# A change to a kernel

A Trainium2 kernel in Tile for eight cores. Each change is traced through the code before it is run; then its result is given, and at the end why.

## The inputs

From the reference program:

~~~python
kernel_name = 'mk_prb_d1_jaxref_r4_de97dd'
_drawn_inputs = setup_float32
def setup_float32(seed: int=0):
    np.random.seed(seed)
    _w = jnp.asarray
    def _L0_attn_setup():
        import jax, jax.numpy as jnp
        import numpy as np
        D_IN = 256
        D_OUT = 256
        key = jax.random.key(0)
        kx, kq, kk, kv = jax.random.split(key, 4)
        B, S = (4, 512)
        scale = 1.0 / np.sqrt(D_IN)
        return {'x': jax.random.normal(kx, (B, S, D_IN), dtype=jnp.float32), 'Wq': jax.random.normal(kq, (D_IN, D_OUT), dtype=jnp.float32) * scale, 'Wk': jax.random.normal(kk, (D_IN, D_OUT), dtype=jnp.float32) * scale, 'Wv': jax.random.normal(kv, (D_IN, D_OUT), dtype=jnp.float32) * scale}
    _L0_attn_in = _L0_attn_setup()
    def _L0_ffn_setup():
        import jax, jax.numpy as jnp
        import numpy as np
        DMODEL = 256
        N_EXPERTS = 16
        EXPERT_SIZE = 64
        K = 4
        key = jax.random.key(0)
        k1, k2, k3, k4 = jax.random.split(key, 4)
        std_sel = 1.0 / np.sqrt(DMODEL)
        std_val = 1.0 / np.sqrt(N_EXPERTS * EXPERT_SIZE)
        return {'x': jax.random.normal(k1, (4, 512, DMODEL), dtype=jnp.float32), 'expert_sel': jax.random.normal(k2, (N_EXPERTS, DMODEL), dtype=jnp.float32) * std_sel, 'keys': jax.random.normal(k3, (N_EXPERTS, DMODEL, EXPERT_SIZE), dtype=jnp.float32) * std_sel, 'values': jax.random.normal(k4, (N_EXPERTS, EXPERT_SIZE, DMODEL), dtype=jnp.float32) * std_val, 'route_scale': jnp.ones((1,), dtype=jnp.float32)}
    _L0_ffn_in = _L0_ffn_setup()
    _d = {'L0_attn_x': _L0_attn_in['x'], 'L0_attn_Wq': _L0_attn_in['Wq'], 'L0_attn_Wk': _L0_attn_in['Wk'], 'L0_attn_Wv': _L0_attn_in['Wv'], 'L0_ffn_expert_sel': _L0_ffn_in['expert_sel'], 'L0_ffn_keys': _L0_ffn_in['keys'], 'L0_ffn_values': _L0_ffn_in['values'], 'L0_ffn_route_scale': _L0_ffn_in['route_scale']}
    _x0 = _d['L0_attn_x']
    _d['L0_attn_x'] = jax.random.normal(jax.random.fold_in(jax.random.key(0), 1), (16, 1024, 256), dtype=_x0.dtype)
    del _x0
    return _d
def setup_float32(seed=0):
    import zlib
    import numpy as np
    out = dict(_drawn_inputs(seed))
    spreads = {}
    factors = {}
    for name, (base, spread) in spreads.items():
        noise = np.random.default_rng([zlib.crc32(name.encode()), seed]).standard_normal(out[name].shape)
        drawn = base * np.exp(spread * noise) if base else spread * noise
        out[name] = jnp.asarray(drawn.astype(out[name].dtype))
    for name, factor in factors.items():
        out[name] = (out[name] * factor).astype(out[name].dtype)
    return out
def setup_inputs():
    return {k: jnp.asarray(v).astype(jnp.bfloat16) for k, v in setup_float32(0).items()}
~~~

## The kernel

This version passes the check below.

~~~python
import concourse.bass as bass
import concourse.tile as tile
from concourse import mybir
from concourse.libnrt import (
    PhysicalAddress,
    get_dma_mask_from_physical,
    logical_to_physical_core_id,
)
from concourse.masks import make_identity
BF = mybir.dt.bfloat16
F32 = mybir.dt.float32
I32 = mybir.dt.int32
ACT = mybir.ActivationFunctionType
OP = mybir.AluOpType
AX = mybir.AxisListType
ET = mybir.EngineType
P = 128
D = 256
S = 1024
NB = 2
NT = 16
NE = 16
EPS = 1e-5
SCALE = 1.0 / 16.0
SIGMA8_LIMIT = 4.2**8
CHUNKS = ((0, 4), (4, 4), (8, 4), (12, 2), (14, 1), (15, 1))
def input_shard_spec():
    return {"L0_attn_x": (("core_a", "core_b", "hbm"), None, None)}
def kernel(tc, ins, outs):
    nc = tc.nc
    x_in = ins["L0_attn_x"]
    out = outs[0]
    with (
        tc.sbuf_pool(name="recv", bufs=1) as rp,
        tc.sbuf_pool(name="const", bufs=1) as cp,
        tc.sbuf_pool(name="main", bufs=1) as mp,
        tc.sbuf_pool(name="work", bufs=2) as wp,
        tc.tile_pool(name="dram", bufs=1, space=bass.MemoryType.DRAM) as dp,
        tc.psum_pool(name="ps", bufs=1) as pp,
    ):
        recv = [
            rp.tile([P, 7, nt, D], BF, name=f"recv{c}")
            for c, (_, nt) in enumerate(CHUNKS)
        ]
        ychunk = [
            rp.tile([P, nt, D], BF, name=f"y{c}") for c, (_, nt) in enumerate(CHUNKS)
        ]
        with tc.collective(
            replica_groups=[list(range(8))],
            shared_outs=[r[:] for r in recv],
            sems=len(CHUNKS),
        ) as cc:
            body(tc, nc, ins, x_in, out, cp, mp, wp, dp, pp, recv, ychunk, cc)
def body(tc, nc, ins, x_in, out, cp, mp, wp, dp, pp, recv, ychunk, cc):
    def bank(tag, bufs, shape=(P, 512), dtype=F32, name=None):
        return pp.tile(list(shape), dtype, tag=tag, bufs=bufs, name=name or f"ps_{tag}")
    wq = cp.tile([P, 2, D], BF, name="wq")
    wk = cp.tile([P, 2, D], BF, name="wk")
    wv = cp.tile([P, 2, D], BF, name="wv")
    xs = mp.tile([P, NT, D], BF, name="xs")
    ksb = cp.tile([P, 2, NE, 64], BF, name="ksb")
    vsb = cp.tile([P, 8, D], BF, name="vsb")
    sel = cp.tile([NE, D], BF, name="sel")
    rsc = cp.tile([P, 1], BF, name="rsc")
    xr = x_in.rearrange("b (t p) d -> p (b t) d", p=P)
    nc.scalar.dma_start(out=wq[:], in_=ins["L0_attn_Wq"].rearrange("(k p) e -> p k e", p=P))
    nc.sync.dma_start(out=xs[:, 0:4, :], in_=xr[:, 0:4, :])
    nc.scalar.dma_start(out=wk[:], in_=ins["L0_attn_Wk"].rearrange("(k p) e -> p k e", p=P))
    nc.sync.dma_start(out=xs[:, 4:8, :], in_=xr[:, 4:8, :])
    nc.scalar.dma_start(out=sel[:], in_=ins["L0_ffn_expert_sel"][:, :])
    nc.scalar.dma_start(out=wv[:], in_=ins["L0_attn_Wv"].rearrange("(k p) e -> p k e", p=P))
    nc.sync.dma_start(out=xs[:, 8:12, :], in_=xr[:, 8:12, :])
    nc.sync.dma_start(out=xs[:, 12:16, :], in_=xr[:, 12:16, :])
    keys = ins["L0_ffn_keys"]
    for k in range(2):
        nc.sync.dma_start(
            out=ksb[:, k, :, :],
            in_=keys[:, k * P : (k + 1) * P, :].rearrange("e p h -> p e h"),
        )
    nc.sync.dma_start(
        out=vsb[:],
        in_=ins["L0_ffn_values"].rearrange("e h d -> (e h) d").rearrange("(k p) d -> p k d", p=P),
    )
    nc.sync.dma_start(out=rsc[:], in_=ins["L0_ffn_route_scale"][:].partition_broadcast(P))
    ident = cp.tile([P, P], BF, name="ident")
    make_identity(nc, ident[:])
    tri = cp.tile([P, P], BF, name="tri")
    nc.gpsimd.memset(tri[:], 1.0)
    nc.gpsimd.affine_select(
        out=tri[:], in_=tri[:], compare_op=OP.is_ge, fill=0.0, base=0,
        pattern=[[1, P]], channel_multiplier=-1,
    )
    negm = cp.tile([P, P], F32, name="negm")
    nc.gpsimd.memset(negm[:], 0.0)
    nc.gpsimd.affine_select(
        out=negm[:], in_=negm[:], compare_op=OP.is_ge, fill=-3.0e38, base=0,
        pattern=[[-1, P]], channel_multiplier=1,
    )
    epst = cp.tile([P, 1], F32, name="epst")
    nc.vector.memset(epst[:], EPS)
    ones = cp.tile([P, 1], F32, name="ones")
    nc.vector.memset(ones[:], 1.0)
    vaug = mp.tile([P, NT, 258], BF, name="vaug")
    nc.gpsimd.memset(vaug[:, :, 256:257], 1.0)
    wt = []
    for nm, w in (("q", wq), ("k", wk)):
        pt = bank("h", 2, (P, 2, D), BF, name=f"pt{nm}")
        for e in range(2):
            for k in range(2):
                nc.tensor.transpose(pt[:, e, k * P : (k + 1) * P], w[:, k, e * P : (e + 1) * P], ident[:])
        t = cp.tile([P, 2, D], BF, name=f"w{nm}T")
        nc.vector.tensor_copy(t[:], pt[:])
        wt.append(t)
    wqT, wkT = wt
    pa = bank("s", 3, (P, 2, D), name="pa")
    for k in range(2):
        for e in range(2):
            nc.tensor.matmul(pa[:, k, :], wqT[:, e, k * P : (k + 1) * P], wkT[:, e, :], start=e == 0, stop=e == 1)
    a_bf = cp.tile([P, 2, D], BF, name="a_bf")
    nc.scalar.copy(a_bf[:], pa[:])
    ac = cp.tile([P, 2, D], BF, name="ac")
    acol = cp.tile([P, 2], F32, name="acol")
    nc.vector.tensor_copy(acol[:], pa[:, :, 128])
    for k in range(2):
        nc.vector.tensor_scalar(ac[:, k, :], pa[:, k, :], acol[:, k : k + 1], None, OP.subtract)
    pselT = bank("h", 2, (P, 2, NE), BF, name="pselT")
    for k in range(2):
        nc.tensor.transpose(pselT[:, k, :], sel[:, k * P : (k + 1) * P], ident[:NE, :NE])
    selT = cp.tile([P, 2, NE], BF, name="selT")
    nc.vector.tensor_copy(selT[:], pselT[:])
    prev = a_bf
    for rnd in range(2):
        pb = bank("s", 3, (P, 2, D), name=f"pb{rnd}")
        for m in range(2):
            for k in range(2):
                nc.tensor.matmul(pb[:, m, :], prev[:, k, m * P : (m + 1) * P], prev[:, k, :], start=k == 0, stop=k == 1)
        if rnd == 0:
            prev = cp.tile([P, 2, D], BF, name="gram")
            nc.scalar.copy(prev[:], pb[:])
    junk = cp.tile([P, 2, D], BF, name="junk")
    ssq = cp.tile([P, 1], F32, name="ssq")
    nc.scalar.activation(junk[:], pb[:], ACT.Square, accum_out=ssq[:])
    pf = bank("f", 1, (P, 512), name="pf")
    nc.tensor.matmul(pf[0:1, 0:1], ssq[:], ones[:], start=True, stop=True)
    okf = cp.tile([1, 1], I32, name="okf")
    nc.vector.tensor_scalar(okf[:], pf[0:1, 0:1], SIGMA8_LIMIT, None, OP.is_le)
    xnT = mp.tile([P, 2, NT * P], BF, name="xnT")
    xk1 = mp.tile([P, NT * P], BF, name="xk1")
    zT = mp.tile([P, 2, NT * P], BF, name="zT")
    mv = mp.tile([P, NT, 2], F32, name="mv")
    rstd = mp.tile([P, NT], F32, name="rstd")
    nmr = mp.tile([P, NT], F32, name="nmr")
    lgp = None
    pr = []
    for g in range(4):
        t0 = 4 * g
        st = wp.tile([P, 4, 6], F32, name="st", tag="st")
        for i in range(4):
            nc.vector.bn_stats(st[:, i, :], xs[:, t0 + i, :])
            nc.vector.bn_aggr(mv[:, t0 + i, :], st[:, i, :])
        lnv = wp.tile([P, 4], F32, name="lnv", tag="lnv")
        nc.scalar.activation(lnv[:], mv[:, t0 : t0 + 4, 1], ACT.Ln, bias=epst[:])
        nc.scalar.activation(rstd[:, t0 : t0 + 4], lnv[:], ACT.Exp, scale=-0.5)
        nc.vector.scalar_tensor_tensor(
            nmr[:, t0 : t0 + 4], mv[:, t0 : t0 + 4, 0], -1.0, rstd[:, t0 : t0 + 4], OP.mult, OP.mult
        )
        xn = wp.tile([P, 4, D], BF, name="xn", tag="xn")
        for i in range(4):
            t = t0 + i
            eng = nc.vector if (g == 0 or i % 2 == 0) else nc.gpsimd
            eng.tensor_scalar(xn[:, i, :], xs[:, t, :], rstd[:, t : t + 1], nmr[:, t : t + 1], OP.mult, OP.add)
        pt = bank("h", 2, (P, 2, 512), BF, name="ptx")
        for i in range(4):
            for k in range(2):
                nc.tensor.transpose(pt[:, k, i * P : (i + 1) * P], xn[:, i, k * P : (k + 1) * P], ident[:])
        q0, q1 = t0 * P, (t0 + 4) * P
        nc.vector.tensor_copy(xnT[:, :, q0:q1], pt[:])
        nc.gpsimd.tensor_copy(xk1[:, q0:q1], xnT[:, 1, q0:q1])
        nc.gpsimd.memset(xk1[0:1, q0:q1], 1.0)
        for m in range(2):
            pz = bank("s", 3, name="pz")
            for k in range(2):
                nc.tensor.matmul(pz[:], ac[:, k, m * P : (m + 1) * P], xnT[:, k, q0:q1], start=k == 0, stop=k == 1)
            nc.scalar.copy(zT[:, m, q0:q1], pz[:])
        if g % 2 == 0:
            lgp = bank("o", 1, (P, 8, NE), name="lgp")
        for j in range(2):
            pv = bank("s", 3, (P, 2, D), name="pv")
            for i in range(2):
                t = t0 + 2 * j + i
                for k in range(2):
                    xT = xnT[:, k, t * P : (t + 1) * P]
                    nc.tensor.matmul(pv[:, i, :], xT, wv[:, k, :], start=k == 0, stop=k == 1)
                    nc.tensor.matmul(lgp[:, t % 8, :], xT, selT[:, k, :], start=k == 0, stop=k == 1)
            t = t0 + 2 * j
            nc.scalar.copy(vaug[:, t : t + 2, 0:D], pv[:])
        if g % 2 == 1:
            e = wp.tile([P, 8, NE], F32, name="sige", tag="sige")
            nc.scalar.activation(e[:], lgp[:], ACT.Exp, scale=-1.0)
            pr.append(e)
    gb = []
    gsb = mp.tile([P, 8, NT * P], BF, name="gsb")
    for b in range(NB):
        e = pr[b]
        p1 = wp.tile([P, 8, NE], F32, name="p1", tag="p1")
        nc.vector.tensor_scalar(p1[:], e[:], 1.0, None, OP.add)
        prob = wp.tile([P, 8, NE], F32, name="prob", tag="prob")
        nc.vector.reciprocal(prob[:], p1[:])
        top = wp.tile([P, 8, 8], F32, name="top", tag="top")
        rest = wp.tile([P, 8, NE], F32, name="rest", tag="rest")
        for t in range(8):
            nc.vector.max(top[:, t, :], prob[:, t, :])
        ssum = wp.tile([P, 8], F32, name="ssum", tag="ssum")
        nc.vector.tensor_reduce(ssum[:], top[:, :, 0:4], AX.X, OP.add)
        nc.vector.memset(top[:, :, 4:8], -1.0)
        for t in range(8):
            nc.vector.match_replace(rest[:, t, :], top[:, t, :], prob[:, t, :], 0.0)
        nc.vector.tensor_scalar(ssum[:], ssum[:], 1e-9, None, OP.max)
        rs = wp.tile([P, 8], F32, name="rs", tag="rs")
        nc.vector.reciprocal(rs[:], ssum[:])
        nc.vector.tensor_scalar(rs[:], rs[:], rsc[:], None, OP.mult)
        nc.vector.tensor_tensor(prob[:], prob[:], rest[:], OP.subtract)
        gt = wp.tile([P, NE, 8], BF, name="gt", tag="gt")
        nc.vector.tensor_tensor(
            gt[:].rearrange("p e t -> p t e"), prob[:], rs[:].unsqueeze(2).to_broadcast([P, 8, NE]), OP.mult
        )
        pg = bank("f", 1, (P, P), BF, name="pg")
        nc.tensor.transpose(pg[:], gt[:].rearrange("p e t -> p (e t)"), ident[:])
        gT = wp.tile([P, P], BF, name="gT", tag="gT")
        nc.vector.tensor_copy(gT[:], pg[:])
        gd = dp.tile([P, P], BF, name=f"gd{b}")
        nc.sync.dma_start(out=gd[:], in_=gT[:])
        gv = gd[:].rearrange("(r o t) q -> o r (t q)", o=2, t=8)
        for h in range(2):
            for o in range(2):
                nc.sync.dma_start(
                    out=gsb[64 * o : 64 * o + 64, :, b * S + h * 512 : b * S + h * 512 + 512],
                    in_=gv[o, :, h * 512 : h * 512 + 512].partition_broadcast(64),
                )
    okv = nc.values_load(okf[:], engines=[ET.PE, ET.DVE, ET.SP], min_val=0, max_val=1)
    md = dp.tile([NT, P], BF, name="md")
    with tc.If(okv == 0):
        mx = mp.tile([P, NT], F32, name="mx")
        mx2 = mp.tile([P, NT, 2], F32, name="mx2")
        for t in range(NT):
            b, i = divmod(t, 8)
            ncols = (i + 1) * P
            for c in range(2):
                w = min(512, ncols - c * 512)
                if w <= 0:
                    continue
                ps = bank("s", 3, name="psm")
                for k in range(2):
                    nc.tensor.matmul(
                        ps[:, 0:w], zT[:, k, t * P : (t + 1) * P],
                        xnT[:, k, b * S + c * 512 : b * S + c * 512 + w], start=k == 0, stop=k == 1,
                    )
                if c * 512 + w == ncols:
                    nc.vector.tensor_tensor(ps[:, w - P : w], ps[:, w - P : w], negm[:], OP.add)
                nc.vector.tensor_reduce(mx2[:, t, c : c + 1], ps[:, 0:w], AX.X, OP.max)
            if i >= 4:
                nc.vector.tensor_tensor(mx[:, t : t + 1], mx2[:, t, 0:1], mx2[:, t, 1:2], OP.max)
            else:
                nc.vector.tensor_copy(mx[:, t : t + 1], mx2[:, t, 0:1])
        mneg = mp.tile([P, NT], BF, name="mneg")
        nc.vector.tensor_scalar(mneg[:], mx[:], -1.0, None, OP.mult)
        pm = bank("f", 1, (NT, P), BF, name="pm")
        nc.tensor.transpose(pm[:], mneg[:], ident[:])
        mT = mp.tile([NT, P], BF, name="mT")
        nc.vector.tensor_copy(mT[:], pm[:])
        nc.sync.dma_start(out=md[:], in_=mT[:])
        nc.sync.dma_start(out=zT[0:1, 1, :], in_=md[:].rearrange("t q -> (t q)").unsqueeze(0))
    state = {}
    def scores(g, j):
        b, hf = divmod(g, 2)
        pt = state[g]["pt"]
        lo = max(hf * 512, j * P)
        w = hf * 512 + 512 - lo
        ps = bank("s", 3, name="psc")
        q0 = b * S + lo
        k0 = b * S + j * P
        nc.tensor.matmul(ps[:, 0:w], xnT[:, 0, k0 : k0 + P], zT[:, 0, q0 : q0 + w], start=True, stop=False)
        nc.tensor.matmul(ps[:, 0:w], xk1[:, k0 : k0 + P], zT[:, 1, q0 : q0 + w], start=False, stop=True)
        off = lo - hf * 512
        nc.scalar.activation(pt[:, j, off : off + w], ps[:, 0:w], ACT.Exp, scale=SCALE)
        if j * P >= hf * 512:
            nc.gpsimd.affine_select(
                out=pt[:, j, off : off + P], in_=pt[:, j, off : off + P], compare_op=OP.is_ge, fill=0.0,
                base=0, pattern=[[1, P]], channel_multiplier=-1,
            )
    def ffn1(g, m):
        gh = state[g]["gh"]
        ph = bank("h", 2, name="ph")
        for k in range(2):
            nc.tensor.matmul(
                ph[:], ksb[:, k, 2 * m : 2 * m + 2, :].rearrange("p e h -> p (e h)"),
                xnT[:, k, g * 512 : g * 512 + 512], start=k == 0, stop=k == 1,
            )
        nc.vector.scalar_tensor_tensor(
            gh[:, m, :], ph[:], 0.0, gsb[:, m, g * 512 : g * 512 + 512], OP.max, OP.mult
        )
    def pv_part(g, i):
        b, hf = divmod(g, 2)
        pt = state[g]["pt"]
        t = 4 * g + i
        n = 4 * hf + i + 1
        po = bank("o", 1, (P, 257), name="po")
        for j in range(n):
            nc.tensor.matmul(
                po[:], pt[:, j, i * P : (i + 1) * P], vaug[:, b * 8 + j, 0:257], start=j == 0, stop=j == n - 1
            )
        rl = wp.tile([P, 1], F32, name="rl", tag="rl")
        nc.vector.reciprocal(rl[:], po[:, 256:257])
        t1 = wp.tile([P, D], F32, name="t1", tag="t1")
        nc.vector.scalar_tensor_tensor(t1[:], po[:, 0:D], rl[:], xs[:, t, :], OP.mult, OP.add)
        state[g][f"t1{i}"] = t1
    def ffn2(g, i):
        gh = state[g]["gh"]
        t = 4 * g + i
        pf = bank("f", 1, (P, D), name="pff")
        for m in range(8):
            nc.tensor.matmul(pf[:], gh[:, m, i * P : (i + 1) * P], vsb[:, m, :], start=m == 0, stop=m == 7)
        c = next(n for n, (a, k) in enumerate(CHUNKS) if a <= t < a + k)
        a, nt = CHUNKS[c]
        nc.vector.tensor_tensor(ychunk[c][:, t - a, :], state[g][f"t1{i}"][:], pf[:], OP.add)
        if t == a + nt - 1:
            ship(c)
    outv = out.rearrange("(r b) s d -> b s r d", b=2)
    def ship(c):
        a, nt = CHUNKS[c]
        for arm in tc.SwitchCoreId([ET.Pool, ET.SP], n=128):
            rank = arm.logical % 8
            base = arm.logical - rank
            dst = PhysicalAddress.from_phys(
                logical_to_physical_core_id(base, arm.node_id_4), node_id=arm.node_id_4
            )
            if rank:
                cc.remote_dma(
                    recv[c][:, rank - 1, :, :], ychunk[c][:], remote_sem=cc.sems[c],
                    pid=dst.pnc, routing_id=dst.rid,
                    dma_engine_mask=get_dma_mask_from_physical(arm.pa.phys, dst.phys),
                )
            else:
                if c == 0:
                    cc.wait_entry_barrier(synchronizes=[recv[0][:]])
                for t in range(a, a + nt):
                    b, i = divmod(t, 8)
                    nc.sync.dma_start(out=out[b, i * P : (i + 1) * P, :], in_=ychunk[c][:, t - a, :])
                inc = sum(
                    bin(
                        get_dma_mask_from_physical(
                            logical_to_physical_core_id(base + r, arm.node_id_4), dst.phys
                        )
                    ).count("1")
                    for r in range(1, 8)
                )
                cc.wait_inc(cc.sems[c], inc, acquire=[recv[c][:]])
                for t in range(a, a + nt):
                    b, i = divmod(t, 8)
                    nc.sync.dma_start(
                        out=outv[b, i * P : (i + 1) * P, 1:8, :], in_=recv[c][:, :, t - a, :]
                    )
    for step in range(5):
        g, pg_ = step, step - 1
        work_a, work_b = [], []
        if g < 4:
            state[g] = {
                "pt": wp.tile([P, 8, 512], BF, name="ptile", tag="ptile"),
                "gh": wp.tile([P, 8, 512], BF, name="gh", tag="gh"),
            }
            nk = 4 * (g % 2) + 4
            for j in range(8):
                if j < nk:
                    work_a.append(lambda g=g, j=j: scores(g, j))
                work_a.append(lambda g=g, j=j: ffn1(g, j))
        if pg_ >= 0:
            for i in range(4):
                work_b.append(lambda g=pg_, i=i: pv_part(g, i))
                work_b.append(lambda g=pg_, i=i: ffn2(g, i))
        n = max(len(work_a), len(work_b))
        ia = ib = 0
        for s in range(n):
            while ia * n < (s + 1) * len(work_a):
                work_a[ia]()
                ia += 1
            while ib * n < (s + 1) * len(work_b):
                work_b[ib]()
                ib += 1
~~~

## The check

Each version is built for the chip and then run in the instruction-level simulator with its race detector on. The run must end, and the outputs must be finite and agree with the reference within bounds. A version can fail by a data race, a semaphore race, a deadlock, NaN or inf, wrong values, a read of memory that it has not written, or a refusal by the build. The simulator fills memory that was never written with NaN and refuses most reads of bytes that still belong to an earlier tile. Tile gives a tile its slot at its first write; tiles of one tag take their slots in the order in which the code first writes them, while other ready work may be reordered; a deadlock over slots is found when the kernel is built. The race detector takes semaphore waits and drains, with what follows from them, as order. Queue order serves between TensorE's matmuls and transposes, except in the row-tile case below; on another engine it does not order a compute instruction's write after an earlier compute instruction's read, whatever the distance. It also counts as data races, when nothing orders them, two engines on one PSUM bank and 32-partition quadrant, reads included; two matmuls from different row tiles of one tiling mode into one bank and quadrant; and two Pool instructions in which different Q7 cores both read or both write the same 16 partitions, the cores being counted from each operand's start partition. A wait on an engine's compute instruction covers its earlier compute instructions. Most reads of SBUF or PSUM bytes last written under another tensor's name are refused, padding included.

## Change 1, to the kernel above

~~~diff
--- before.py
+++ after.py
@@ -23,7 +23,7 @@
 EPS = 1e-5
 SCALE = 1.0 / 16.0
 SIGMA8_LIMIT = 4.2**8
-CHUNKS = ((0, 4), (4, 4), (8, 4), (12, 2), (14, 1), (15, 1))
+CHUNKS = ((0, 2), (2, 2), (4, 2), (6, 2), (8, 2), (10, 2), (12, 2), (14, 1), (15, 1))
 def input_shard_spec():
     return {"L0_attn_x": (("core_a", "core_b", "hbm"), None, None)}
 def kernel(tc, ins, outs):
@@ -50,7 +50,8 @@
             shared_outs=[r[:] for r in recv],
             sems=len(CHUNKS),
         ) as cc:
-            body(tc, nc, ins, x_in, out, cp, mp, wp, dp, pp, recv, ychunk, cc)
+            with tc.manual_schedule(engines={ET.PE, ET.Activation, ET.DVE, ET.Pool}):
+                body(tc, nc, ins, x_in, out, cp, mp, wp, dp, pp, recv, ychunk, cc)
 def body(tc, nc, ins, x_in, out, cp, mp, wp, dp, pp, recv, ychunk, cc):
     def bank(tag, bufs, shape=(P, 512), dtype=F32, name=None):
         return pp.tile(list(shape), dtype, tag=tag, bufs=bufs, name=name or f"ps_{tag}")
@@ -82,53 +83,221 @@
         in_=ins["L0_ffn_values"].rearrange("e h d -> (e h) d").rearrange("(k p) d -> p k d", p=P),
     )
     nc.sync.dma_start(out=rsc[:], in_=ins["L0_ffn_route_scale"][:].partition_broadcast(P))
+    warm = cp.tile([P, 512], BF, name="warm")
+    nc.vector.memset(warm[:], 0.0)
+    ones = cp.tile([P, 1], F32, name="ones")
+    nc.vector.memset(ones[:], 1.0)
+    half = cp.tile([P, 4], F32, name="half")
+    nc.vector.memset(half[:], -0.5)
+    dume = cp.tile([P, 1], F32, name="dume")
+    nc.scalar.activation(dume[:], ones[:], ACT.Exp)
     ident = cp.tile([P, P], BF, name="ident")
     make_identity(nc, ident[:])
-    tri = cp.tile([P, P], BF, name="tri")
-    nc.gpsimd.memset(tri[:], 1.0)
-    nc.gpsimd.affine_select(
-        out=tri[:], in_=tri[:], compare_op=OP.is_ge, fill=0.0, base=0,
-        pattern=[[1, P]], channel_multiplier=-1,
-    )
     negm = cp.tile([P, P], F32, name="negm")
     nc.gpsimd.memset(negm[:], 0.0)
     nc.gpsimd.affine_select(
         out=negm[:], in_=negm[:], compare_op=OP.is_ge, fill=-3.0e38, base=0,
         pattern=[[-1, P]], channel_multiplier=1,
     )
-    epst = cp.tile([P, 1], F32, name="epst")
-    nc.vector.memset(epst[:], EPS)
-    ones = cp.tile([P, 1], F32, name="ones")
-    nc.vector.memset(ones[:], 1.0)
     vaug = mp.tile([P, NT, 258], BF, name="vaug")
     nc.gpsimd.memset(vaug[:, :, 256:257], 1.0)
+    def spin(n):
+        for _ in range(n):
+            pw = bank("o", 1, name="pw")
+            nc.tensor.matmul(pw[:], warm[:, 0:P], warm[:], start=True, stop=True)
+    xnT = mp.tile([P, 2, NT * P], BF, name="xnT")
+    xk1 = mp.tile([P, NT * P], BF, name="xk1")
+    zT = mp.tile([P, 2, NT * P], BF, name="zT")
+    mv = mp.tile([P, NT, 2], F32, name="mv")
+    rstd = mp.tile([P, NT], F32, name="rstd")
+    nmr = mp.tile([P, NT], F32, name="nmr")
+    ac = cp.tile([P, 2, D], BF, name="ac")
+    selT = cp.tile([P, 2, NE], BF, name="selT")
+    xns, pts, es, gts = {}, {}, {}, {}
+    gsb = mp.tile([P, 8, NT * P], BF, name="gsb")
+    def stats(g, lo=0, hi=4):
+        for t in range(4 * g + lo, 4 * g + hi):
+            st = wp.tile([P, 6], F32, name="st", tag="st", bufs=4)
+            nc.vector.bn_stats(st[:], xs[:, t, :])
+            nc.vector.bn_aggr(mv[:, t, :], st[:])
+    def scale(g):
+        sl = slice(4 * g, 4 * g + 4)
+        ve = wp.tile([P, 4], F32, name="ve", tag="ve")
+        nc.vector.tensor_scalar(ve[:], mv[:, sl, 1], EPS, None, OP.add)
+        nc.gpsimd.tensor_tensor(rstd[:, sl], ve[:], half[:], OP.pow)
+    def norm(g):
+        sl = slice(4 * g, 4 * g + 4)
+        nc.vector.scalar_tensor_tensor(nmr[:, sl], mv[:, sl, 0], -1.0, rstd[:, sl], OP.mult, OP.mult)
+        xn = wp.tile([P, 4, D], BF, name="xn", tag="xn")
+        xns[g] = xn
+        for i in range(4):
+            t = 4 * g + i
+            sc, bi = rstd[:, t : t + 1], nmr[:, t : t + 1]
+            if i < 2:
+                nc.vector.tensor_scalar(xn[:, i, :], xs[:, t, :], sc, bi, OP.mult, OP.add)
+            elif i == 2:
+                nc.scalar.activation(xn[:, i, :], xs[:, t, :], ACT.Identity, scale=sc, bias=bi)
+            else:
+                nc.gpsimd.tensor_scalar(xn[:, i, :], xs[:, t, :], sc, bi, OP.mult, OP.add)
+    def trans(g):
+        xn = xns.pop(g)
+        pt = bank("h", 3, (P, 2, 512), BF, name="ptx")
+        pts[g] = pt
+        for i in range(4):
+            for k in range(2):
+                nc.tensor.transpose(pt[:, k, i * P : (i + 1) * P], xn[:, i, k * P : (k + 1) * P], ident[:])
+    def trans_out(g):
+        pt = pts.pop(g)
+        q = slice(g * 512, g * 512 + 512)
+        nc.scalar.copy(xnT[:, 0, q], pt[:, 0, :])
+        nc.vector.tensor_copy(xnT[:, 1, q], pt[:, 1, :])
+        nc.gpsimd.tensor_copy(xk1[:, q], xnT[:, 1, q])
+        nc.gpsimd.memset(xk1[0:1, q], 1.0)
+    def zproj(g):
+        q = slice(g * 512, g * 512 + 512)
+        for m in range(2):
+            pz = bank("s", 3, name="pz")
+            for k in range(2):
+                nc.tensor.matmul(pz[:], ac[:, k, m * P : (m + 1) * P], xnT[:, k, q], start=k == 0, stop=k == 1)
+            if m == 0:
+                nc.scalar.copy(zT[:, m, q], pz[:])
+            else:
+                nc.vector.tensor_copy(zT[:, m, q], pz[:])
+    def vproj(g):
+        lgp = bank("o", 1, (P, 4, NE), name="lgp")
+        for j in range(2):
+            pv = bank("s", 3, (P, 2, D), name="pv")
+            for i in range(2):
+                t = 4 * g + 2 * j + i
+                for k in range(2):
+                    xT = xnT[:, k, t * P : (t + 1) * P]
+                    nc.tensor.matmul(lgp[:, 2 * j + i, :], xT, selT[:, k, :], start=k == 0, stop=k == 1)
+                    nc.tensor.matmul(pv[:, i, :], xT, wv[:, k, :], start=k == 0, stop=k == 1)
+            t = 4 * g + 2 * j
+            if j == 1:
+                e = wp.tile([P, 4, NE], F32, name="sige", tag="sige")
+                es[g] = e
+                nc.scalar.activation(e[:], lgp[:], ACT.Exp, scale=-1.0)
+            nc.scalar.copy(vaug[:, t : t + 2, 0:D], pv[:])
+    def gate(g):
+        e = es.pop(g)
+        prob = wp.tile([P, 4, NE], F32, name="prob", tag="prob")
+        nc.vector.tensor_scalar(e[:], e[:], 1.0, None, OP.add)
+        nc.vector.reciprocal(prob[:], e[:])
+        top = wp.tile([P, 4, 8], F32, name="top", tag="top")
+        rest = wp.tile([P, 4, NE], F32, name="rest", tag="rest")
+        for t in range(4):
+            nc.vector.max(top[:, t, :], prob[:, t, :])
+        ssum = wp.tile([P, 4], F32, name="ssum", tag="ssum")
+        nc.vector.tensor_reduce(ssum[:], top[:, :, 0:4], AX.X, OP.add)
+        nc.vector.memset(top[:, :, 4:8], -1.0)
+        for t in range(4):
+            nc.vector.match_replace(rest[:, t, :], top[:, t, :], prob[:, t, :], 0.0)
+        nc.vector.tensor_scalar(ssum[:], ssum[:], 1e-9, None, OP.max)
+        rs = wp.tile([P, 4], F32, name="rs", tag="rs")
+        nc.vector.reciprocal(rs[:], ssum[:])
+        nc.vector.tensor_tensor(prob[:], prob[:], rest[:], OP.subtract)
+        nc.vector.tensor_scalar(rs[:], rs[:], rsc[:], None, OP.mult)
+        gt = wp.tile([P, NE, 4], BF, name="gt", tag="gt")
+        gts[g] = gt
+        nc.vector.tensor_tensor(
+            gt[:].rearrange("p e t -> p t e"), prob[:], rs[:].unsqueeze(2).to_broadcast([P, 4, NE]), OP.mult
+        )
+    def gate_out(g):
+        gt = gts.pop(g)
+        pg = bank("f", 1, (64, P), BF, name="pg")
+        nc.tensor.transpose(pg[:], gt[:].rearrange("p e t -> p (e t)"), ident[:])
+        gT = wp.tile([64, P], BF, name="gT", tag="gT")
+        nc.scalar.copy(gT[:], pg[:])
+        gd = dp.tile([64, P], BF, name=f"gd{g}")
+        nc.sync.dma_start(out=gd[:], in_=gT[:])
+        gv = gd[:].rearrange("(r o t) q -> o r (t q)", o=2, t=4)
+        for o in range(2):
+            nc.sync.dma_start(
+                out=gsb[64 * o : 64 * o + 64, :, g * 512 : g * 512 + 512], in_=gv[o].partition_broadcast(64)
+            )
+    hrs = {}
+    def ffn1(g, m):
+        gh = gsb[:, m, g * 512 : g * 512 + 512]
+        ph = bank("h", 3, name="ph")
+        for k in range(2):
+            nc.tensor.matmul(
+                ph[:], ksb[:, k, 2 * m : 2 * m + 2, :].rearrange("p e h -> p (e h)"),
+                xnT[:, k, g * 512 : g * 512 + 512], start=k == 0, stop=k == 1,
+            )
+        if g < 2 or m % 2 == 0:
+            hr = wp.tile([P, 512], BF, name="hr", tag=f"hr{min(g, 2)}", bufs=8 if g < 2 else 3)
+            hrs[g, m] = hr
+            nc.scalar.activation(hr[:], ph[:], ACT.Relu)
+            if g >= 2:
+                gating(g, m)
+        else:
+            nc.vector.scalar_tensor_tensor(gh, ph[:], 0.0, gh, OP.max, OP.mult)
+    def gating(g, m):
+        gh = gsb[:, m, g * 512 : g * 512 + 512]
+        nc.vector.tensor_tensor(gh, hrs.pop((g, m))[:], gh, OP.mult)
+    spin(6)
     wt = []
     for nm, w in (("q", wq), ("k", wk)):
-        pt = bank("h", 2, (P, 2, D), BF, name=f"pt{nm}")
+        pt = bank("h", 3, (P, 2, D), BF, name=f"pt{nm}")
         for e in range(2):
             for k in range(2):
                 nc.tensor.transpose(pt[:, e, k * P : (k + 1) * P], w[:, k, e * P : (e + 1) * P], ident[:])
         t = cp.tile([P, 2, D], BF, name=f"w{nm}T")
-        nc.vector.tensor_copy(t[:], pt[:])
+        nc.scalar.copy(t[:], pt[:])
         wt.append(t)
     wqT, wkT = wt
+    stats(0)
+    scale(0)
+    stats(1, 0, 2)
+    pselT = bank("f", 1, (P, 2, NE), BF, name="pselT")
+    for k in range(2):
+        nc.tensor.transpose(pselT[:, k, :], sel[:, k * P : (k + 1) * P], ident[:NE, :NE])
+    spin(1)
     pa = bank("s", 3, (P, 2, D), name="pa")
     for k in range(2):
         for e in range(2):
             nc.tensor.matmul(pa[:, k, :], wqT[:, e, k * P : (k + 1) * P], wkT[:, e, :], start=e == 0, stop=e == 1)
+    acol = cp.tile([P, 2], F32, name="acol")
+    nc.scalar.mul(acol[:], pa[:, :, 128], -1.0)
+    norm(0)
+    for k in range(2):
+        nc.scalar.activation(ac[:, k, :], pa[:, k, :], ACT.Identity, bias=acol[:, k : k + 1])
+    spin(2)
+    trans(0)
+    nc.vector.tensor_copy(selT[:], pselT[:])
+    trans_out(0)
+    stats(1, 2, 4)
+    scale(1)
     a_bf = cp.tile([P, 2, D], BF, name="a_bf")
-    nc.scalar.copy(a_bf[:], pa[:])
-    ac = cp.tile([P, 2, D], BF, name="ac")
-    acol = cp.tile([P, 2], F32, name="acol")
-    nc.vector.tensor_copy(acol[:], pa[:, :, 128])
-    for k in range(2):
-        nc.vector.tensor_scalar(ac[:, k, :], pa[:, k, :], acol[:, k : k + 1], None, OP.subtract)
-    pselT = bank("h", 2, (P, 2, NE), BF, name="pselT")
-    for k in range(2):
-        nc.tensor.transpose(pselT[:, k, :], sel[:, k * P : (k + 1) * P], ident[:NE, :NE])
-    selT = cp.tile([P, 2, NE], BF, name="selT")
-    nc.vector.tensor_copy(selT[:], pselT[:])
+    nc.vector.tensor_copy(a_bf[:], pa[:])
+    zproj(0)
+    vproj(0)
+    norm(1)
+    trans(1)
+    stats(2)
+    scale(2)
+    trans_out(1)
+    for m in range(4):
+        ffn1(0, m)
+    gate(0)
+    zproj(1)
+    vproj(1)
+    gate_out(0)
+    norm(2)
+    trans(2)
+    stats(3)
+    scale(3)
+    trans_out(2)
+    for m in range(4, 8):
+        ffn1(0, m)
+    gate(1)
+    zproj(2)
+    vproj(2)
+    gate_out(1)
     prev = a_bf
+    junk = cp.tile([P, 2, D], BF, name="junk")
+    ssq = cp.tile([P, 1], F32, name="ssq")
     for rnd in range(2):
         pb = bank("s", 3, (P, 2, D), name=f"pb{rnd}")
         for m in range(2):
@@ -137,106 +306,27 @@
         if rnd == 0:
             prev = cp.tile([P, 2, D], BF, name="gram")
             nc.scalar.copy(prev[:], pb[:])
-    junk = cp.tile([P, 2, D], BF, name="junk")
-    ssq = cp.tile([P, 1], F32, name="ssq")
-    nc.scalar.activation(junk[:], pb[:], ACT.Square, accum_out=ssq[:])
+            norm(3)
+            trans(3)
+            trans_out(3)
+        else:
+            nc.scalar.activation(junk[:], pb[:], ACT.Square, accum_out=ssq[:])
+    for m in range(4):
+        ffn1(1, m)
     pf = bank("f", 1, (P, 512), name="pf")
     nc.tensor.matmul(pf[0:1, 0:1], ssq[:], ones[:], start=True, stop=True)
     okf = cp.tile([1, 1], I32, name="okf")
     nc.vector.tensor_scalar(okf[:], pf[0:1, 0:1], SIGMA8_LIMIT, None, OP.is_le)
-    xnT = mp.tile([P, 2, NT * P], BF, name="xnT")
-    xk1 = mp.tile([P, NT * P], BF, name="xk1")
-    zT = mp.tile([P, 2, NT * P], BF, name="zT")
-    mv = mp.tile([P, NT, 2], F32, name="mv")
-    rstd = mp.tile([P, NT], F32, name="rstd")
-    nmr = mp.tile([P, NT], F32, name="nmr")
-    lgp = None
-    pr = []
-    for g in range(4):
-        t0 = 4 * g
-        st = wp.tile([P, 4, 6], F32, name="st", tag="st")
-        for i in range(4):
-            nc.vector.bn_stats(st[:, i, :], xs[:, t0 + i, :])
-            nc.vector.bn_aggr(mv[:, t0 + i, :], st[:, i, :])
-        lnv = wp.tile([P, 4], F32, name="lnv", tag="lnv")
-        nc.scalar.activation(lnv[:], mv[:, t0 : t0 + 4, 1], ACT.Ln, bias=epst[:])
-        nc.scalar.activation(rstd[:, t0 : t0 + 4], lnv[:], ACT.Exp, scale=-0.5)
-        nc.vector.scalar_tensor_tensor(
-            nmr[:, t0 : t0 + 4], mv[:, t0 : t0 + 4, 0], -1.0, rstd[:, t0 : t0 + 4], OP.mult, OP.mult
-        )
-        xn = wp.tile([P, 4, D], BF, name="xn", tag="xn")
-        for i in range(4):
-            t = t0 + i
-            eng = nc.vector if (g == 0 or i % 2 == 0) else nc.gpsimd
-            eng.tensor_scalar(xn[:, i, :], xs[:, t, :], rstd[:, t : t + 1], nmr[:, t : t + 1], OP.mult, OP.add)
-        pt = bank("h", 2, (P, 2, 512), BF, name="ptx")
-        for i in range(4):
-            for k in range(2):
-                nc.tensor.transpose(pt[:, k, i * P : (i + 1) * P], xn[:, i, k * P : (k + 1) * P], ident[:])
-        q0, q1 = t0 * P, (t0 + 4) * P
-        nc.vector.tensor_copy(xnT[:, :, q0:q1], pt[:])
-        nc.gpsimd.tensor_copy(xk1[:, q0:q1], xnT[:, 1, q0:q1])
-        nc.gpsimd.memset(xk1[0:1, q0:q1], 1.0)
-        for m in range(2):
-            pz = bank("s", 3, name="pz")
-            for k in range(2):
-                nc.tensor.matmul(pz[:], ac[:, k, m * P : (m + 1) * P], xnT[:, k, q0:q1], start=k == 0, stop=k == 1)
-            nc.scalar.copy(zT[:, m, q0:q1], pz[:])
-        if g % 2 == 0:
-            lgp = bank("o", 1, (P, 8, NE), name="lgp")
-        for j in range(2):
-            pv = bank("s", 3, (P, 2, D), name="pv")
-            for i in range(2):
-                t = t0 + 2 * j + i
-                for k in range(2):
-                    xT = xnT[:, k, t * P : (t + 1) * P]
-                    nc.tensor.matmul(pv[:, i, :], xT, wv[:, k, :], start=k == 0, stop=k == 1)
-                    nc.tensor.matmul(lgp[:, t % 8, :], xT, selT[:, k, :], start=k == 0, stop=k == 1)
-            t = t0 + 2 * j
-            nc.scalar.copy(vaug[:, t : t + 2, 0:D], pv[:])
-        if g % 2 == 1:
-            e = wp.tile([P, 8, NE], F32, name="sige", tag="sige")
-            nc.scalar.activation(e[:], lgp[:], ACT.Exp, scale=-1.0)
-            pr.append(e)
-    gb = []
-    gsb = mp.tile([P, 8, NT * P], BF, name="gsb")
-    for b in range(NB):
-        e = pr[b]
-        p1 = wp.tile([P, 8, NE], F32, name="p1", tag="p1")
-        nc.vector.tensor_scalar(p1[:], e[:], 1.0, None, OP.add)
-        prob = wp.tile([P, 8, NE], F32, name="prob", tag="prob")
-        nc.vector.reciprocal(prob[:], p1[:])
-        top = wp.tile([P, 8, 8], F32, name="top", tag="top")
-        rest = wp.tile([P, 8, NE], F32, name="rest", tag="rest")
-        for t in range(8):
-            nc.vector.max(top[:, t, :], prob[:, t, :])
-        ssum = wp.tile([P, 8], F32, name="ssum", tag="ssum")
-        nc.vector.tensor_reduce(ssum[:], top[:, :, 0:4], AX.X, OP.add)
-        nc.vector.memset(top[:, :, 4:8], -1.0)
-        for t in range(8):
-            nc.vector.match_replace(rest[:, t, :], top[:, t, :], prob[:, t, :], 0.0)
-        nc.vector.tensor_scalar(ssum[:], ssum[:], 1e-9, None, OP.max)
-        rs = wp.tile([P, 8], F32, name="rs", tag="rs")
-        nc.vector.reciprocal(rs[:], ssum[:])
-        nc.vector.tensor_scalar(rs[:], rs[:], rsc[:], None, OP.mult)
-        nc.vector.tensor_tensor(prob[:], prob[:], rest[:], OP.subtract)
-        gt = wp.tile([P, NE, 8], BF, name="gt", tag="gt")
-        nc.vector.tensor_tensor(
-            gt[:].rearrange("p e t -> p t e"), prob[:], rs[:].unsqueeze(2).to_broadcast([P, 8, NE]), OP.mult
-        )
-        pg = bank("f", 1, (P, P), BF, name="pg")
-        nc.tensor.transpose(pg[:], gt[:].rearrange("p e t -> p (e t)"), ident[:])
-        gT = wp.tile([P, P], BF, name="gT", tag="gT")
-        nc.vector.tensor_copy(gT[:], pg[:])
-        gd = dp.tile([P, P], BF, name=f"gd{b}")
-        nc.sync.dma_start(out=gd[:], in_=gT[:])
-        gv = gd[:].rearrange("(r o t) q -> o r (t q)", o=2, t=8)
-        for h in range(2):
-            for o in range(2):
-                nc.sync.dma_start(
-                    out=gsb[64 * o : 64 * o + 64, :, b * S + h * 512 : b * S + h * 512 + 512],
-                    in_=gv[o, :, h * 512 : h * 512 + 512].partition_broadcast(64),
-                )
+    gate(2)
+    zproj(3)
+    vproj(3)
+    gate_out(2)
+    for m in range(4, 8):
+        ffn1(1, m)
+    gate(3)
+    gate_out(3)
+    for m in range(8):
+        gating(0, m)
     okv = nc.values_load(okf[:], engines=[ET.PE, ET.DVE, ET.SP], min_val=0, max_val=1)
     md = dp.tile([NT, P], BF, name="md")
     with tc.If(okv == 0):
@@ -270,10 +360,12 @@
         nc.vector.tensor_copy(mT[:], pm[:])
         nc.sync.dma_start(out=md[:], in_=mT[:])
         nc.sync.dma_start(out=zT[0:1, 1, :], in_=md[:].rearrange("t q -> (t q)").unsqueeze(0))
-    state = {}
+    pps, xfs = {}, {}
     def scores(g, j):
         b, hf = divmod(g, 2)
-        pt = state[g]["pt"]
+        if g not in pps:
+            pps[g] = wp.tile([P, 8, 512], BF, name="ptile", tag="ptile")
+        pt = pps[g]
         lo = max(hf * 512, j * P)
         w = hf * 512 + 512 - lo
         ps = bank("s", 3, name="psc")
@@ -288,20 +380,17 @@
                 out=pt[:, j, off : off + P], in_=pt[:, j, off : off + P], compare_op=OP.is_ge, fill=0.0,
                 base=0, pattern=[[1, P]], channel_multiplier=-1,
             )
-    def ffn1(g, m):
-        gh = state[g]["gh"]
-        ph = bank("h", 2, name="ph")
-        for k in range(2):
-            nc.tensor.matmul(
-                ph[:], ksb[:, k, 2 * m : 2 * m + 2, :].rearrange("p e h -> p (e h)"),
-                xnT[:, k, g * 512 : g * 512 + 512], start=k == 0, stop=k == 1,
-            )
-        nc.vector.scalar_tensor_tensor(
-            gh[:, m, :], ph[:], 0.0, gsb[:, m, g * 512 : g * 512 + 512], OP.max, OP.mult
-        )
+    def ffn2(g, i):
+        t = 4 * g + i
+        pf = bank("f", 1, (P, D), name="pff")
+        for m in range(8):
+            nc.tensor.matmul(pf[:], gsb[:, m, t * P : (t + 1) * P], vsb[:, m, :], start=m == 0, stop=m == 7)
+        xf = wp.tile([P, D], F32, name="xf", tag="xf", bufs=3)
+        nc.vector.tensor_tensor(xf[:], xs[:, t, :], pf[:], OP.add)
+        xfs[t] = xf
     def pv_part(g, i):
         b, hf = divmod(g, 2)
-        pt = state[g]["pt"]
+        pt = pps[g]
         t = 4 * g + i
         n = 4 * hf + i + 1
         po = bank("o", 1, (P, 257), name="po")
@@ -311,18 +400,9 @@
             )
         rl = wp.tile([P, 1], F32, name="rl", tag="rl")
         nc.vector.reciprocal(rl[:], po[:, 256:257])
-        t1 = wp.tile([P, D], F32, name="t1", tag="t1")
-        nc.vector.scalar_tensor_tensor(t1[:], po[:, 0:D], rl[:], xs[:, t, :], OP.mult, OP.add)
-        state[g][f"t1{i}"] = t1
-    def ffn2(g, i):
-        gh = state[g]["gh"]
-        t = 4 * g + i
-        pf = bank("f", 1, (P, D), name="pff")
-        for m in range(8):
-            nc.tensor.matmul(pf[:], gh[:, m, i * P : (i + 1) * P], vsb[:, m, :], start=m == 0, stop=m == 7)
         c = next(n for n, (a, k) in enumerate(CHUNKS) if a <= t < a + k)
         a, nt = CHUNKS[c]
-        nc.vector.tensor_tensor(ychunk[c][:, t - a, :], state[g][f"t1{i}"][:], pf[:], OP.add)
+        nc.vector.scalar_tensor_tensor(ychunk[c][:, t - a, :], po[:, 0:D], rl[:], xfs.pop(t)[:], OP.mult, OP.add)
         if t == a + nt - 1:
             ship(c)
     outv = out.rearrange("(r b) s d -> b s r d", b=2)
@@ -360,23 +440,20 @@
                     nc.sync.dma_start(
                         out=outv[b, i * P : (i + 1) * P, 1:8, :], in_=recv[c][:, :, t - a, :]
                     )
-    for step in range(5):
-        g, pg_ = step, step - 1
+    for g in range(5):
         work_a, work_b = [], []
         if g < 4:
-            state[g] = {
-                "pt": wp.tile([P, 8, 512], BF, name="ptile", tag="ptile"),
-                "gh": wp.tile([P, 8, 512], BF, name="gh", tag="gh"),
-            }
-            nk = 4 * (g % 2) + 4
+            for j in range(4 * (g % 2) + 4):
+                work_a.append(lambda g=g, j=j: scores(g, j))
+        if g < 2:
             for j in range(8):
-                if j < nk:
-                    work_a.append(lambda g=g, j=j: scores(g, j))
-                work_a.append(lambda g=g, j=j: ffn1(g, j))
-        if pg_ >= 0:
+                work_a.append(lambda g=g + 2, j=j: ffn1(g, j))
+        if g == 0:
+            work_a += [lambda m=m: gating(1, m) for m in range(8)]
+        else:
             for i in range(4):
-                work_b.append(lambda g=pg_, i=i: pv_part(g, i))
-                work_b.append(lambda g=pg_, i=i: ffn2(g, i))
+                work_b.append(lambda g=g - 1, i=i: ffn2(g, i))
+                work_b.append(lambda g=g - 1, i=i: pv_part(g, i))
         n = max(len(work_a), len(work_b))
         ia = ib = 0
         for s in range(n):
~~~

### Trace

1. Hunks in order.
 - CHUNKS goes from 6 to 9 entries, so there are 9 `recv`/`ychunk` tiles and `sems=9`.
 - `body` runs under `tc.manual_schedule` for PE, Activation, DVE and Pool. SP is not listed.
 - Setup adds `warm`, `half`, `dume`. `tri`, `epst` go. `ones` moves up.
 - New helpers: `spin` (tag "o"), `stats`/`scale` (Pool pow), `norm` (three engines), `trans`/`trans_out` (tag "h", now 3), `zproj`, `vproj`, `gate`, `gate_out` ([64,P] transposes, tag "f"), `ffn1` with `hr` tags, `gating` in place in `gsb`.
 - The straight-line prologue is reordered.
 - `gh`, `t1` go; `xf` (bufs 3) arrives. `ffn2` now precedes `pv_part`, and the final write moves to `pv_part`.
 - The step loop is rebuilt.

2. PSUM space. Tags: "h" 3, "s" 3, "o" 1, "f" 1, so 8 banks of 2 KiB. `ptx` is 2×512×2 = 2048 B; `pa` 2×256×4 = 2048 B; `po` 1028 B. It fits exactly.

3. SBUF space, bytes per partition.
 - recv 7·16·512 = 57344 and y 8192: 65536, unchanged by the chunk split.
 - const about 20000 (`ksb`, `vsb` 4096 each, weights 3072, transposed weights 2048, `warm` 1024, `ac`/`a_bf`/`gram`/`junk` 4096, the rest small).
 - main about 70432, with `gsb` 32768.
 - work: `xn` 4096, hr0 and hr1 8192 each, hr2 3072, `ptile` 16384, `xf` 3072, small tiles about 3000: about 46000.
 - Sum about 201900, against about 208 KiB. About 11000 remain.

4. Under fixed program order, can a slot wait on a reader written later? Each tag is walked.
 - "o": nine `pw` tiles with no reader, then `lgp` per group. The Exp read of `lgp(g)` is inside `vproj(g)`, before the next one. `po` is read by `rl` and the final op before the next `po`.
 - "f": `pselT` is read by the `selT` copy before `gate_out(0)`. Next come `pg0`, `pg1`, `pf` (read by `okf` at once), `pg2`, `pg3`, `pm`, `pff`; each is read before its successor's write.
 - "s": `pa` is last read by `a_bf`, printed before `zproj(0)`. With 3 slots, the pair of `pz` and first `pv` follow that read.
 - "h": `ptx1` has only `stats(2)`, `scale(2)` before its `trans_out(1)`; no "h" write lies between.
 No cycle arises here.

5. SBUF work tags. hr0: `ffn1(0,0..7)` writes 8 tiles, all read by `gating(0,m)` after `gate_out(3)`; bufs 8, no ninth. hr1: the same, with `gating(1,m)` at the tail of step 0. hr2: even m of groups 2 and 3, each gated immediately; 3 slots suffice. `sige`, `gt`, `gT`: 2 slots, one live at a time, apart from the DMA read of `gT`, which depends on no later work. `ptile`: the third, at `scores(2,0)`, needs `pv_part(0,*)`, all emitted in step 1. `xf`: written by `ffn2(g,i)`, popped by the next `pv_part(g,i)`. These slots turn over.

6. Loop by hand. Step 0: work_a = 4 scores + 8 `ffn1(2)` + 8 gatings = 20; work_b empty. Step 1: 8 + 8 and 8. Step 2: 4 scores with `ffn2(1)`, whose `gsb` group was gated in step 0. Step 3: 8 scores with group 2, whose `ffn1` ran in step 0. Step 4: group 3, from step 1. Every `gsb` slice read by `ffn2` has its product written earlier.

7. Is the `gsb` content still in the right places? `gt` flattens to row e·4+t. With o=2, t=4, row = (2r+o)·4+t, so e = 2r+o. `gv[o]` is [8, 512], broadcast to 64 partitions at 64·o. `ffn1` m takes experts 2m and 2m+1 as partitions 0–63 and 64–127. Tile r=m matches, and t·128+q matches tokens within the group. Relu into bf16 followed by the product adds one bf16 rounding, nothing larger.

8. Is the shifted `ac` still zero at column 128? `acol` = −pa[:, :, 128] in fp32, then Identity with that bias. The Trainium skill (ScalarE: Activation LUTs) states scale and bias are one fused fp32 multiply-add, so pa + (−pa) is exactly 0. Row 0 of `zT[:,1]` then starts at 0 and meets the ones row of `xk1`; the `If` replaces it when needed. The algebra holds.

9. Group statistics: `ve` = var + EPS, `half` holds −0.5, Pool `pow` gives (var+EPS)^−0.5. All operands are [P,4] fp32 in SBUF, so the ban on GpSimd reading PSUM is not touched. Whether Pool's tensor_tensor has pow, the Trainium skill does not say; this remains a small build risk. `norm(3)` follows `scale(3)`; `norm(0)` follows `scale(0)`.

10. PSUM collisions: `trans_out` has ScalarE read `pt[:,0,:]` and VectorE read `pt[:,1,:]`, one bank. The Trainium skill's PSUM page counts even read against read as a collision. Here both go through one tile, and Tile serialises two engines on the same bank within a tensor. `pa` read by ACT, then by DVE, is the same case. PSUM writes by PE wait for releases.

11. Accumulation groups. In `vproj`, `lgp` and `pv` matmuls interleave but sit in different banks; within `lgp` each 16-column group completes k=0,1 before the next start. A start clears bits, not data, so finished columns stay. `pv[:, 0]` ends before `pv[:, 1]` begins. `ptx` transposes never accumulate.

12. First writers. `warm`, `half`, `ones` are memset before use; `vaug` column 256 is memset and column 257 unread. `pt[:, j, off:]` in scores skips columns for j·128 > hf·512, and `pv_part` reads only j ≤ 4·hf+i, at columns i·128 ≥ off: written. `top` 0:4 is reduced before the memset of 4:8. No unwritten byte is met. Removed `tri`, `epst`, `state` have no surviving reader.

13. Shipping. Tiles finish in order t = 0..15; t=1 ships c=0, t=3 c=1, up to t=15 c=8. The barrier is still in c == 0. Each chunk has its own semaphore, and `inc` sums the seven masks. On rank 0, SP may block in `wait_inc`, but all `gsb` loads precede the first ship, and senders need no later rank-0 work. Pool's later affine_selects follow the ship in program order, and `ychunk` does not depend on them. No cycle.

14. Operand legality: the final op reads `po` as the only PSUM tensor, with `rl` a pointer and `xf` in SBUF; `xf` reads `xs` and `pf`, one PSUM input. `scalar.activation` with pointer scale and bias is allowed.

15. Weighing: no certain fault emerged. Riskiest access: two engines reading one `ptx` bank, closed by Tile's same-bank dependency between `scalar.copy(xnT[:, 0, q], pt[:, 0, :])` and the VectorE copy. Residual doubt lies in Pool pow and the manual schedule around the control blocks. The forecast is a pass.

Verdict before the run: it passes the check (chance of passing: 82 in 100).

### Result

The version passed the check.

## Why change 1 passed

A near version deadlocked:

~~~text
concourse.bass_interp.DeadlockException: Deadlock detected!
Tile gh3_1204 (needed by I-1208, InstActivation from kernel.py::231) is waiting for a slot of tag 'gh0' of pool 'main' (bufs=1); all of that tag's slots are held by gh0_344.
Tile ph_1237 (needed by I-1238, InstMatmult from kernel.py::226) is waiting for a slot of tag 'h' of pool 'ps' (bufs=3); all of that tag's slots are held by ph_1205, ph_1221, ph_1225.
If the tiles on a line above must be live at the same time, raise bufs= for their tag or give some of them another tag.
[cut]
~~~

From that version to this one:

~~~diff
--- before.py
+++ after.py
@@ -217,9 +217,7 @@
                 out=gsb[64 * o : 64 * o + 64, :, g * 512 : g * 512 + 512], in_=gv[o].partition_broadcast(64)
             )
-    ghs = {}
+    hrs = {}
     def ffn1(g, m):
-        if g not in ghs:
-            ghs[g] = mp.tile([P, 8, 512], BF, name=f"gh{g}", tag=f"gh{g % 3}")
-        gh = ghs[g]
+        gh = gsb[:, m, g * 512 : g * 512 + 512]
         ph = bank("h", 3, name="ph")
         for k in range(2):
@@ -229,14 +227,14 @@
             )
         if g < 2 or m % 2 == 0:
-            nc.scalar.activation(gh[:, m, :], ph[:], ACT.Relu)
+            hr = wp.tile([P, 512], BF, name="hr", tag=f"hr{min(g, 2)}", bufs=8 if g < 2 else 3)
+            hrs[g, m] = hr
+            nc.scalar.activation(hr[:], ph[:], ACT.Relu)
             if g >= 2:
                 gating(g, m)
         else:
-            nc.vector.scalar_tensor_tensor(
-                gh[:, m, :], ph[:], 0.0, gsb[:, m, g * 512 : g * 512 + 512], OP.max, OP.mult
-            )
+            nc.vector.scalar_tensor_tensor(gh, ph[:], 0.0, gh, OP.max, OP.mult)
     def gating(g, m):
-        gh = ghs[g]
-        nc.vector.tensor_tensor(gh[:, m, :], gh[:, m, :], gsb[:, m, g * 512 : g * 512 + 512], OP.mult)
+        gh = gsb[:, m, g * 512 : g * 512 + 512]
+        nc.vector.tensor_tensor(gh, hrs.pop((g, m))[:], gh, OP.mult)
     spin(6)
     wt = []
@@ -384,9 +382,8 @@
             )
     def ffn2(g, i):
-        gh = ghs[g]
         t = 4 * g + i
         pf = bank("f", 1, (P, D), name="pff")
         for m in range(8):
-            nc.tensor.matmul(pf[:], gh[:, m, i * P : (i + 1) * P], vsb[:, m, :], start=m == 0, stop=m == 7)
+            nc.tensor.matmul(pf[:], gsb[:, m, t * P : (t + 1) * P], vsb[:, m, :], start=m == 0, stop=m == 7)
         xf = wp.tile([P, D], F32, name="xf", tag="xf", bufs=3)
         nc.vector.tensor_tensor(xf[:], xs[:, t, :], pf[:], OP.add)
~~~

The easiest place to break was the slot turnover of the FFN buffers under a manual schedule, where PE, Activation, DVE and Pool keep the written order. In the near version `ffn1` allocated `gh` from pool `main` with `tag=f"gh{g % 3}"`, so group 3 shared `gh0` with group 0. The message says `gh3_1204`, first written by an InstActivation, waited for `gh0_344`. `gh0` is released only after its last reader, `ffn2(0, 3)`.

In the loop, `ffn1(3, j)` and `ffn2(0, i)` are both step 1 work: work_a has 16 entries and work_b 8, so the first `ffn1(3, 0)` is emitted with `ffn2(0, 3)` still to come. The Relu heads Activation's fixed order, `ph` slots fill behind it (the message's `ph_1237` line), and PE cannot reach the matmuls that would free `gh0`.

Here `gh = gsb[:, m, g * 512 : g * 512 + 512]` gives every group its own columns, so no slot is shared. The only SBUF tile that `ffn1` now allocates is `hr`, with `bufs=8 if g < 2 else 3`: eight tiles for groups 0 and 1 under separate tags, and for later groups `gating(g, m)` reads each tile at once. `ffn2` reads `gsb` itself. The slot rule comes from the message; the order from the code.

On a chip. No chip run of this version is shown, and a pass in the simulator leaves that open.

The trace in hindsight. The forecast was right. Steps 5 and 6 decided it: the `hr` counts and the emission order leave no slot waiting on later work.

False: step 13, "On rank 0, SP may block in `wait_inc`". `cc.wait_inc(cc.sems[c], inc, acquire=[recv[c][:]])` only declares the count; it executes nothing, and the later DMAs reading `recv[c]` wait.

Step 9 left Pool `pow` open and step 15 the manual schedule; the pass settles both for the build and simulator.

To carry over. When a change fixes engine order with a manual schedule, run each rotating tag by hand: in straight-line code, outside `tc.If` and other control-flow blocks, the first write of a tile reusing a slot is safe when it is emitted after every reader of the tile that holds it; where it comes earlier, check that no engine must get past that write, or past slots filling behind it, to reach those readers.
